# A change to a kernel

A Trainium2 kernel in raw Bass. Each change is traced through the code before it is run; then its result is given, and at the end why.

## The inputs

From the reference program:

~~~python
kernel_name = 'mk_flamingo_gated_d1_seqx_r2_c77b94'
~~~

The reference program's inputs, by name, type and shape:

~~~text
x: float32 [2, 2048, 512]
ctx_1024: float32 [2, 77, 512]
g_xattn: float32 [1]
g_ffn: float32 [1]
L0_xattn_Wq: float32 [512, 512]
L0_xattn_Wk: float32 [512, 512]
L0_xattn_Wv: float32 [512, 512]
L0_xattn_Wo: float32 [512, 512]
L0_ffn_w_gate: int32 [1536, 512]
L0_ffn_w_up: int32 [1536, 512]
L0_ffn_w_down: int32 [512, 1536]
~~~

## The kernel

This version passes the check below. Parts that the changes do not touch are left out, as marked.

~~~python
import concourse.bass as bass
from concourse import mybir
from contextlib import ExitStack
def flamingo_gated_block(
    nc: bass.Bass,
    x: bass.AP,
    ctx_t: bass.AP,
    g_xattn: bass.AP,
    g_ffn: bass.AP,
    wq_t: bass.AP,
    wk_t: bass.AP,
    wv_t: bass.AP,
# ... lines 13 to 18 left out
):
# ... lines 20 to 23 left out
    P = 128
    B, SQ, D = x.shape
    SK = ctx_t.shape[1] // B
    HID = w_gate_t.shape[1]
    H, HD = 16, 32
    SCALE = HD ** -0.5
    NEG = -1e9
    EPS = 1e-5
    W_SCALE = 1.0 / 127.0
    KD = D // P
    TT = 4
    TB = TT * P
    NB = B * SQ // TB
    BPB = SQ // TB
    HG = P // HD
    G = H // HG
    GK = HG * SK
    UH = H // 2
# ... lines 42 to 45 left out
    x_f = x.rearrange("b s d -> (b s) d").rearrange("(n t p) d -> n p t d", p=P, t=TT)
    out_f = out.rearrange("b s d -> (b s) d").rearrange("(n t p) d -> n p t d", p=P, t=TT)
    mid_f = x_mid.rearrange("(n t p) d -> n p t d", p=P, t=TT)
    def t_base(n):
        return 4 + 16 * n
    V_AT = 4 + 4
    M_Q1 = V_AT + 6
    def m_base(n):
        return M_Q1 + 4 + 12 * (n - 1) - (4 if isinstance(n, int) and n == NB else 0)
    def h_base(n):
        return 8 + 8 * (n - 1)
    T_P2 = t_base(NB - 1) + 12
    M_LAST = m_base(NB)
    M_P2 = M_LAST + 8
    H_LAST = h_base(NB - 1) + 4
    ctx = ExitStack()
    with ctx:
        def sb(name, shape, dt=f32, where=ctx):
            return where.enter_context(nc.sbuf_tensor(name, shape, dt))
        def sem(name):
            return ctx.enter_context(nc.semaphore(name))
# ... lines 67 to 70 left out
        gate_ffn = sb("gate_ffn", [P, 1])
        bn = sb("bn", [P, TT, 6])
        mv = sb("mv", [P, TT, 2])
        rstd = sb("rstd", [P, TT])
        nmean = sb("nmean", [P, TT])
        half = sb("half", [P, TT])
        mx = sb("mx", [P, 2, H])
        nmx = sb("nmx", [P, 2, UH])
        den = sb("den", [P, 2, H])
        rden = sb("rden", [P, 2, H])
        raw = sb("raw", [P, 3, KD, P * 2], i32)
        with ExitStack() as a1:
            wq = sb("wq", [P, 2, KD, D], f32r, a1)
            xT = sb("xT", [P, 2, KD, TB], f32r, a1)
            x_ln = sb("x_ln", [P, TT, D], f32, a1)
            wv_stage = sb("wv_stage", [P, KD, D], f32, a1)
        w_gu = sb("w_gu", [P, KD, 2 * HID], f32r)
        with ExitStack() as b1:
            qT = sb("qT", [P, 2, G, TB], f32r, b1)
            K = sb("K", [P, 2, B, G, GK], f32r, b1)
            e = sb("e", [P, 2, H, SK], f32, b1)
        with ExitStack() as b2:
            x2 = sb("x2", [P, 2, TT, D], f32, b2)
            xh = sb("xh", [P, TT, D], f32, b2)
            xT2 = sb("xT2", [P, 2, KD, TB], f32r, b2)
# ... lines 96 to 116 left out
        aT = sb("aT", [P, 2, G, TB], f32r)
        wo = sb("wo", [P, 2, KD, D], f32r)
        x_res = sb("x_res", [P, TT, D])
        psum = ctx.enter_context(nc.psum_tensor("psum", [P, 8, 512], f32))
        s_bank = [psum[:, 0:2, :], psum[:, 2:4, :]]
        t_bank = [psum[:, 4, :], psum[:, 5, :]]
        m_bank = [psum[:, 6, :], psum[:, 7, :]]
# ... lines 124 to 130 left out
        ctx_in, rep_in = sem("ctx_in"), sem("rep_in")
        w_hi = sem("w_hi")
# ... lines 133 to 139 stand in the diff
        rstd_ready = sem("rstd_ready")
        x_normed = sem("x_normed")
        dve_passed, pool_passed = sem("dve_passed"), sem("pool_passed")
        t_full, t_hi, t_free = sem("t_full"), sem("t_hi"), sem("t_free")
        m_full, m_hi, m_free = sem("m_full"), sem("m_hi"), sem("m_free")
        s0_full, s1_full = sem("s0_full"), sem("s1_full")
        mx0_done, mx1_done = sem("mx0_done"), sem("mx1_done")
        s0_shifted = sem("s0_shifted")
# ... lines 148 to 155 stand in the diff
        raw_used = sem("raw_used")
        x2_in = [sem(f"x2_in{i}") for i in range(2)]
        bn2_done, stats2_ready = sem("bn2_done"), sem("stats2_ready")
        var2_eps, rstd2_ready = sem("var2_eps"), sem("rstd2_ready")
        x2_normed = sem("x2_normed")
# ... lines 161 to 164 left out
        def raw_parts():
            gate = w_gate_t.rearrange("(k p) h -> p k h", p=P)
            up = w_up_t.rearrange("(k p) h -> p k h", p=P)
            down = w_down_t.rearrange("(k p) d -> p k d", p=P)
            parts = []
            for m in range(MH):
                c = slice(m * P, (m + 1) * P)
                parts.append(([(gate[:, :, c], slice(0, P)), (up[:, :, c], slice(P, 2 * P))],
                              w_gu[:, :, 2 * P * m:2 * P * (m + 1)]))
            for m in range(0, MH, 2):
                parts.append(([(down[:, m:m + 2, :], None)], w_d[:, m:m + 2, :]))
            return parts
        PARTS = raw_parts()
        block = ctx.enter_context(nc.Block())
        @block.sync
# ... lines 180 to 192 stand in the diff
                    sp.wait_ge(m_free, m_base(n) + 5 + t)
# ... lines 194 to 200 stand in the diff
            sp.dma_start(wv_stage[:, :, :], wv_t.rearrange("(k p) n -> p k n", p=P)).then_inc(wv_in, 16)
            ctx_p = ctx_t.rearrange("(k p) (b s) -> p k b s", p=P, b=B)
            for j in range(HG):
                for b in range(B):
                    sp.dma_start(ctx_rep[:, :, b, j * SK:(j + 1) * SK], ctx_p[:, :, b, :]).then_inc(rep_in, 16)
            sp.dma_start(wo_stage[:, :, :], wo_t.rearrange("(k p) n -> p k n", p=P)).then_inc(wo_in, 16)
# ... lines 207 to 216 stand in the diff
                srcs, _ = PARTS[i]
                for src, cols in srcs:
                    if cols is None:
                        dst = raw[:, i % 3].rearrange("p k c -> p (k c)").rearrange("p (m d) -> p m d", d=D)
# ... lines 221 to 239 stand in the diff
                    sp.wait_ge(m_free, M_P2 + 4 * n + t + 1)
                    sp.dma_start(out_f[n, :, t, :], x2[:, slot, t, :]).then_inc(out_done[slot], 16)
            with sp.Fori(0, NB // 2 - 1) as i:
                for s in range(2):
                    store(2 * i + s, s)
                    sp.wait_ge(out_done[s], 64 * i + 64)
                    load_mid(2 * i + s + 2, s)
            for s in range(2):
                store(NB - 2 + s, s)
            for s in range(2):
                sp.wait_ge(out_done[s], 64 * (NB // 2))
        @block.gpsimd
        def _(pool):
            steps = [0]
            def step(ins):
                steps[0] += 1
                ins.then_inc(const_step, 1)
                pool.wait_ge(const_step, steps[0])
            def select(t, pattern, base, channel, fill, op):
                step(nc.gpsimd.affine_select(out=t, in_=t, compare_op=op, fill=fill, base=base,
                                             pattern=pattern, channel_multiplier=channel))
            nc.gpsimd.memset(half[:, :], -0.5).then_inc(half_ready, 1)
            step(nc.gpsimd.memset(ident[:, :], 0.0))
            select(ident[:, :], [[-1, P]], 0, 1, 1.0, ALU.not_equal)
            def normalise(n):
                pool.wait_ge(stats_ready, 4 * n + 4)
                pool.sem_inc(pool_passed, 1)
                nc.gpsimd.tensor_scalar(rstd[:, :], mv[:, :, 1], 1.0, EPS, ALU.mult, ALU.add).then_inc(var_eps, 1)
                nc.gpsimd.tensor_scalar(nmean[:, :], mv[:, :, 0], -1.0, 0.0, ALU.mult, ALU.add).then_inc(var_eps, 1)
                pool.wait_ge(var_eps, 2 * n + 2)
                nc.gpsimd.tensor_tensor(rstd[:, :], rstd[:, :], half[:, :], ALU.pow).then_inc(rstd_ready, 1)
                pool.wait_ge(rstd_ready, n + 1)
                pool.sem_inc(pool_passed, 1)
                for t in range(TT):
# ... lines 274 to 283 stand in the diff
            select(k_mask[:, :, :], [[-HD, HG], [0, SK]], 0, 1, 0.0, ALU.is_ge)
            select(k_mask[:, :, :], [[HD, HG], [0, SK]], HD - 1, -1, 0.0, ALU.is_ge)
            step(nc.gpsimd.memset(v_mask[:, :, :, :], 1.0))
            for c in range(3):
                m = v_mask[:, c]
                select(m, [[-SK, HG], [0, HD]], CS[c], 1, 0.0, ALU.is_ge)
                select(m, [[SK, HG], [0, HD]], SK - 1 - CS[c], -1, 0.0, ALU.is_ge)
            select(v_mask[:, 2], [[0, HG], [0, HD]], -(2 * CH - CS[2]), 1, 0.0, ALU.is_ge)
# ... lines 292 to 306 stand in the diff
                got[i % 3] += 16 * len(srcs)
                pool.wait_ge(raw_in[i % 3], got[i % 3])
# ... lines 309 to 311 left out
                nc.gpsimd.tensor_copy(dst, src).then_inc(raw_used, 1)
            pool.wait_ge(m_full, m_base(NB - 1))
            for t in range(TT):
                probabilities(NB - 1, t)
                convert(t)
            for i in range(TT, MH):
                convert(i)
            pool.wait_ge(m_full, M_LAST + 4)
            def rstd2(n):
                pool.wait_ge(stats2_ready, 4 * n + 4)
                pool.sem_inc(pool_passed, 1)
                nc.gpsimd.tensor_scalar(rstd[:, :], mv[:, :, 1], 1.0, EPS, ALU.mult, ALU.add).then_inc(var2_eps, 1)
                pool.wait_ge(var2_eps, n + 1)
                nc.gpsimd.tensor_tensor(rstd[:, :], rstd[:, :], half[:, :], ALU.pow).then_inc(rstd2_ready, 1)
            def h_low(n, m):
                pool.wait_ge(h_hi, MH * n + m + 1)
                nc.gpsimd.tensor_tensor(hT[:, 1, m, :], hid[:, m % 2, :], hT[:, 0, m, :].bitcast(f32),
                                        ALU.subtract).then_inc(h_lo, 1)
            rstd2(0)
            left = list(range(MH, len(PARTS)))
            for m in range(MH):
                h_low(0, m)
                if left:
                    convert(left.pop(0))
                if m == 6:
                    rstd2(1)
            with pool.Fori(1, NB - 1) as n:
                for m in range(MH):
                    h_low(n, m)
                    if m == 6:
                        rstd2(n + 1)
            for m in range(MH):
                h_low(NB - 1, m)
        @block.scalar
        def _(act):
# ... lines 347 to 357 left out
            def t_high(i, slot, dst, src_rows=P):
                act.wait_ge(t_full, i + 1)
                src = t_bank[slot % 2][0:src_rows, :].rearrange("p (c n) -> p c n", c=4)
                nc.scalar.activation(dst, src, ACT.Copy).then_inc(t_hi, 1)
            def x_high(i, t, dst=None):
                t_high(i, t, (xT if dst is None else dst)[:, 0, :, t * P:(t + 1) * P])
            def p_high(n, t, r, at):
                t_high(t_base(n) + at, at, pT[0:CH, 0, 4 * r:4 * r + 4, t * P:(t + 1) * P], CH)
            def m_high(i, slot, dst):
                act.wait_ge(m_full, i + 1)
                nc.scalar.activation(dst, m_bank[slot % 2][:, :], ACT.Copy).then_inc(m_hi, 1)
            def exp0(n, t):
# ... lines 370 to 381 stand in the diff
            for m in range(G):
                for b in range(B):
                    i = B * m + b
                    kv_high(i, K[:, 0, b, m, :], k_full[:, i % 2].rearrange("p h k -> p (h k)"))
            for m in range(G):
# ... lines 387 to 440 stand in the diff
                nc.scalar.activation(th[:, m % 2, :], psum[:, 2 * (m % 2), :], ACT.Tanh, scale=0.5 * W_SCALE)\
# ... lines 442 to 445 left out
            def ffn(n, more):
# ... lines 447 to 451 left out
                if more:
                    for t in range(TT):
                        x_high(T_P2 + 4 * n + 4 + t, t, xT2)
            ffn(0, True)
            with act.Fori(1, NB - 1) as n:
                ffn(n, True)
            ffn(NB - 1, False)
# ... lines 459 to 465 stand in the diff
                nc.vector.bn_aggr(mv[:, t, :], bn[:, t, :]).then_inc(stats_ready, 1)
# ... lines 467 to 469 left out
            def t_low(i, slot, dst, hi, rows=P):
                dve.wait_ge(t_hi, i + 1)
                src = t_bank[slot % 2][0:rows, :].rearrange("p (c n) -> p c n", c=4)
                nc.vector.tensor_tensor(dst, src, hi.bitcast(f32), ALU.subtract).then_inc(t_free, 1)
            def x_low(i, t, of=None):
                of = xT if of is None else of
                c = slice(t * P, (t + 1) * P)
                t_low(i, t, of[:, 1, :, c], of[:, 0, :, c])
            def p_low(n, t, r, at):
                c = slice(t * P, (t + 1) * P)
                rr = slice(4 * r, 4 * r + 4)
                t_low(t_base(n) + at, at, pT[0:CH, 1, rr, c], pT[0:CH, 0, rr, c], CH)
            def m_low(hi_count, slot, dst, hi):
                dve.wait_ge(m_hi, hi_count)
                nc.vector.tensor_tensor(dst, m_bank[slot % 2][:, :], hi.bitcast(f32), ALU.subtract)\
                    .then_inc(m_free, 1)
            def v_low(n, m):
                m_low(h_base(n) + m + 1, m, aT[:, 1, m, :], aT[:, 0, m, :])
            def q_low(hi_count, m):
                m_low(hi_count, m, qT[:, 1, m, :], qT[:, 0, m, :])
            def unit(u):
                return s_bank[u][:, :, 0:GK].rearrange("p g (h k) -> p g h k", h=HG)
            def shift(n, t):
                dve.wait_ge(s0_full, 4 * n + t + 1)
                nc.vector.reduce_max(mx[:, t % 2, 0:UH], unit(0), AX.X).then_inc(mx0_done, 1)
                dve.wait_ge(mx0_done, 4 * n + t + 1)
                for g in range(2):
                    last = nc.vector.tensor_tensor(
                        e[:, t % 2, g * HG:(g + 1) * HG, :], unit(0)[:, g],
                        mx[:, t % 2, g * HG:(g + 1) * HG].unsqueeze(2).to_broadcast([P, HG, SK]), ALU.subtract)
                last.then_inc(s0_shifted, 1)
                dve.wait_ge(s1_full, 4 * n + t + 1)
                nc.vector.reduce_max(mx[:, t % 2, UH:H], unit(1), AX.X).then_inc(mx1_done, 1)
                dve.wait_ge(mx1_done, 4 * n + t + 1)
                nc.vector.tensor_scalar(nmx[:, t % 2, :], mx[:, t % 2, UH:H], -SCALE, None, ALU.mult)\
# ... lines 505 to 519 stand in the diff
                nc.vector.scalar_tensor_tensor(x_res[:, t, :], m_bank[t % 2][:, :], gate_t[:, 0:1], x_res[:, t, :],
                                               ALU.mult, ALU.add).then_inc(m_free, 1)
            for t in range(TT):
                stats(0, t)
            split_lo(1, wq[:, 1], wq_stage[:, :, :], wq[:, 0])
            for t in range(TT):
                x_low(t, t)
            dve.wait_ge(const_step, 5)
            for m in range(G):
                dve.wait_ge(m_full, m + 1)
                for b in range(B):
                    i = B * m + b
                    full = k_full[:, i % 2]
                    nc.vector.tensor_tensor(
                        full, m_bank[m % 2][:, b * SK:(b + 1) * SK].unsqueeze(1).to_broadcast([P, HG, SK]),
                        k_mask[:, :, :], ALU.mult).then_inc(kv_full, 1)
# ... lines 536 to 539 left out
                low.then_inc(m_free, 1)
            for m in range(G):
                q_low(m + 1, m)
            split_lo(2, wo[:, 1], wo_stage[:, :, :], wo[:, 0])
# ... lines 544 to 554 stand in the diff
                        i = G * B + c
                        dve.wait_ge(m_full, V_AT + c + 1)
                        nc.vector.tensor_tensor(
                            full, m_bank[c % 2][0:CH, :].rearrange("p (m n) -> p m n", m=G),
                            v_mask[0:CH, c % 3].rearrange("p h d -> p (h d)").unsqueeze(1).to_broadcast([CH, G, P]),
                            ALU.mult).then_inc(kv_full, 1)
                        dve.wait_ge(kv_full, i + 1)
                        dve.wait_ge(kv_hi, i + 1)
# ... lines 563 to 633 stand in the diff
                nc.vector.bn_stats(bn[:, t, :], x2[:, slot, t, :]).then_inc(bn2_done, 1)
                dve.wait_ge(bn2_done, 4 * n + t + 1)
                dve.sem_inc(dve_passed, 1)
                nc.vector.bn_aggr(mv[:, t, :], bn[:, t, :]).then_inc(stats2_ready, 1)
            def normalise2(n, slot):
                dve.wait_ge(rstd2_ready, n + 1)
                for t in range(TT):
                    nc.vector.tensor_scalar(xh[:, t, :], x2[:, slot, t, :], mv[:, t, 0:1], rstd[:, t:t + 1],
                                            ALU.subtract, ALU.mult).then_inc(x2_normed, 1)
            def hidden(n, m):
                dve.wait_ge(tanh_done, MH * n + m + 1)
                nc.vector.scalar_tensor_tensor(th[:, m % 2, :], th[:, m % 2, :], 1.0, psum[:, 2 * (m % 2), :],
                                               ALU.add, ALU.mult).then_inc(silu_done, 1)
# ... lines 647 to 650 left out
                else:
# ... lines 652 to 662 stand in the diff
                    if more and 2 <= m < 2 + TT:
# ... lines 664 to 678 stand in the diff
                ffn(2 * i + 1, 1, 16 * i + 32, True)
                ffn(2 * i + 2, 0, 16 * i + 32, True)
            ffn(NB - 1, 1, 0, False)
        @block.tensor
        def _(pe):
            def product(dst, terms):
                for j, (stat, mov) in enumerate(terms):
# ... lines 686 to 688 left out
            def t_wait(i, always=False):
                if always or not (isinstance(i, int) and i < 2):
                    pe.wait_ge(t_free, i - 1)
            def m_wait(i):
                if not (isinstance(i, int) and i < 2):
                    pe.wait_ge(m_free, i - 1)
            def transpose_x(i, t, normed, ready, src):
                pe.wait_ge(ready, normed)
                t_wait(i)
                for k in range(KD):
                    last = nc.tensor.transpose(t_bank[t % 2][:, k * P:(k + 1) * P], src[:, t, k * P:(k + 1) * P],
# ... lines 700 to 707 stand in the diff
                    g, c = divmod(4 * r + j, 3)
                    last = nc.tensor.transpose(t_bank[at % 2][0:CH, j * P:(j + 1) * P],
                                               rows[:, g * GK + CS[c]:g * GK + CS[c] + CH], ident[:, :])
                last.then_inc(t_full, 1)
            def query(i, m):
                m_wait(i)
# ... lines 714 to 721 stand in the diff
                        m = 2 * u + g
                        terms = [(qT[:, a, m, t * P:(t + 1) * P], K[:, c, b, m, :]) for a, c in CROSS]
                        if masked:
                            terms.append((ident[:, :], causal[:, :, :].rearrange("p h k -> p (h k)")))
                        last = product(s_bank[u][:, g, 0:GK], terms)
                    last.then_inc((s0_full, s1_full)[u], 1)
            def values(i, m, b, split):
                pe.wait_ge(t_free, split)
                m_wait(i)
                product(m_bank[m % 2][:, :],
                        [(V[0:CH, a, b, 3 * m + c, :], pT[0:CH, d, 3 * m + c, :]) for c in range(3) for a, d in CROSS]
                        ).then_inc(m_full, 1)
            def project(i, t):
                m_wait(i)
                product(m_bank[t % 2][:, :],
                        [(aT[:, a, m, t * P:(t + 1) * P], wo[:, c, m, :]) for m in range(G) for a, c in CROSS]
                        ).then_inc(m_full, 1)
            pe.wait_ge(const_step, 2)
            for t in range(TT):
                transpose_x(t, t, t + 1, x_normed, x_ln)
            pe.wait_ge(ctx_in, 16)
            pe.wait_ge(wk_in, 16)
            for m in range(G):
                m_wait(m)
                product(m_bank[m % 2][:, 0:B * SK],
                        [(wk_stage[:, k, m * P:(m + 1) * P], ctx_stage[:, k, :]) for k in range(KD)]
                        ).then_inc(m_full, 1)
            pe.wait_ge(w_split, 1)
            pe.wait_ge(t_free, 4)
            for m in range(G):
                query(4 + m, m)
            pe.wait_ge(consts_ready, 1)
# ... lines 754 to 761 stand in the diff
                    for c in range(3 * B):
                        m_wait(V_AT + c)
                        product(m_bank[c % 2][0:CH, :],
# ... lines 765 to 815 stand in the diff
                    step(b * BPB, b, b - 1, True, False, True)
                with pe.Fori(b * BPB + 1, (b + 1) * BPB - (b == B - 1)) as n:
                    step(n, b, b, False, False, True)
# ... lines 819 to 827 stand in the diff
                        pe.wait_ge(gu_free, MH * n + m - 1)
                else:
                    pe.wait_ge(gu_free, MH * n + m - 1)
                if weights is not None:
                    pe.wait_ge(raw_used, weights)
                for j in range(2):
                    c = (2 * m + j) * P
                    last = product(psum[:, 2 * (m % 2) + j, :],
                                   [(w_gu[:, k, c:c + P], xT2[:, a, k, :]) for k in range(KD) for a in range(2)])
                last.then_inc(gu_full, 1)
            def down(n, t):
                m_wait(M_P2 + 4 * n + t)
                terms = [(hT[:, a, m, t * P:(t + 1) * P], w_d[:, m, :]) for m in range(MH) for a in range(2)]
                for j, (stat, mov) in enumerate(terms):
                    if t == 0 and j % 2 == 0:
                        pe.wait_ge(h_lo, MH * n + j // 2 + 1)
                    last = nc.tensor.matmul(m_bank[t % 2][:, :], stat, mov, start=(j == 0), stop=(j == len(terms) - 1))
                last.then_inc(m_full, 1)
            def ffn(n, more, first=False):
# ... lines 847 to 861 stand in the diff
            ffn(NB - 1, False)
# ... lines 863 to 886 left out
~~~

## The check

Each version is built for the chip and then run in the instruction-level simulator with its race detector on. The run must end, and the outputs must be finite and agree with the reference within bounds. A version can fail by a data race, a semaphore race, a deadlock, NaN or inf, wrong values, a read of memory that it has not written, or a refusal by the build. The simulator fills memory that was never written with NaN and refuses most reads of bytes that still belong to an earlier tile.

## Change 1, to the kernel above

~~~diff
--- before.py
+++ after.py
@@ -133,7 +133,7 @@
         w_split = sem("w_split")
         kv_full = sem("kv_full")
         kv_hi = sem("kv_hi")
-        x_in = sem("x_in")
+        x_in = [sem(f"x_in{t}") for t in range(TT)]
         bn_done = sem("bn_done")
         stats_ready = sem("stats_ready")
         var_eps = sem("var_eps")
@@ -148,8 +148,8 @@
         nmx_ready = sem("nmx_ready")
         exp0_done, exp1_done = sem("exp0_done"), sem("exp1_done")
         sum_done = sem("sum_done")
-        rden_ready = sem("rden_ready")
-        p_ready = sem("p_ready")
+        rden0_ready, rden1_ready = sem("rden0_ready"), sem("rden1_ready")
+        p0_ready, p1_ready = sem("p0_ready"), sem("p1_ready")
         res_in = [sem(f"res_in{t}") for t in range(TT)]
         mid_out = [sem(f"mid_out{t}") for t in range(TT)]
         raw_in = [sem(f"raw_in{i}") for i in range(3)]
@@ -180,13 +180,16 @@
         def _(sp):
             def load_x(n, first=False):
                 if not first:
-                    sp.wait_ge(t_full, t_base(n - 2) + 10)
-                sp.dma_start(x_ln[:, :, :], x_f[n]).then_inc(x_in, 16)
-            def residual(n, first=False, between={}):
+                    sp.wait_ge(t_full, t_base(n - 2) + 4)
+                for t in range(TT):
+                    sp.dma_start(x_ln[:, t, :], x_f[n, :, t, :]).then_inc(x_in[t], 16)
+            def residual(n, first=False, ahead=False, between={}):
                 for t in range(TT):
                     if not first:
                         sp.wait_ge(mid_out[t], 16 * (n - 1))
                     sp.dma_start(x_res[:, t, :], x_f[n - 1, :, t, :]).then_inc(res_in[t], 16)
+                if ahead:
+                    load_x(n + 2)
                 for i in between.get(-1, []):
                     fetch(i)
                 for t in range(TT):
@@ -194,7 +197,7 @@
                     sp.dma_start(mid_f[n - 1, :, t, :], x_res[:, t, :]).then_inc(mid_out[t], 16)
                     for i in between.get(t, []):
                         fetch(i)
-            sp.dma_start(x_ln[:, :, :], x_f[0]).then_inc(x_in, 16)
+            load_x(0, first=True)
             sp.dma_start(wq_stage[:, :, :], wq_t.rearrange("(k p) n -> p k n", p=P)).then_inc(wq_in, 16)
             sp.dma_start(ctx_stage[:, :, :], ctx_t.rearrange("(k p) n -> p k n", p=P)).then_inc(ctx_in, 16)
             sp.dma_start(wk_stage[:, :, :], wk_t.rearrange("(k p) n -> p k n", p=P)).then_inc(wk_in, 16)
@@ -207,10 +210,10 @@
             sp.wait_ge(t_full, 4)
             load_x(1, first=True)
             load_x(2)
-            residual(1, first=True)
-            with sp.Fori(2, NB - 1) as n:
-                load_x(n + 1)
-                residual(n)
+            residual(1, first=True, ahead=True)
+            with sp.Fori(2, NB - 2) as n:
+                residual(n, ahead=True)
+            residual(NB - 2)
             def fetch(i):
                 if i >= 3:
                     sp.wait_ge(raw_used, i - 2)
@@ -221,19 +224,16 @@
                     else:
                         dst = raw[:, i % 3, :, cols]
                     sp.dma_start(dst, src).then_inc(raw_in[i % 3], 16)
+            def load_mid(n, slot):
+                sp.dma_start(x2[:, slot], mid_f[n]).then_inc(x2_in[slot], 16)
             for i in range(3):
                 fetch(i)
             residual(NB - 1, between={1: [3], 3: [4]})
-            residual(NB, between={-1: [5, 6]})
-            def load_mid(n, slot):
-                sp.dma_start(x2[:, slot], mid_f[n]).then_inc(x2_in[slot], 16)
-            for t in range(TT):
-                sp.wait_ge(mid_out[t], 16 * NB)
-            sp.wait_ge(p_ready, 4 * NB)
-            sp.wait_ge(t_full, T_P2)
+            sp.wait_ge(s1_full, 4 * NB)
             load_mid(0, 0)
             load_mid(1, 1)
-            for i in range(7, len(PARTS)):
+            residual(NB, between={-1: [5, 6], 1: [7], 3: [8]})
+            for i in range(9, len(PARTS)):
                 fetch(i)
             def store(n, slot):
                 for t in range(TT):
@@ -274,10 +274,12 @@
                     nc.gpsimd.tensor_scalar(x_ln[:, t, :], x_ln[:, t, :], nmean[:, t:t + 1], rstd[:, t:t + 1],
                                             ALU.add, ALU.mult).then_inc(x_normed, 1)
             def probabilities(n, t):
-                pool.wait_ge(rden_ready, 4 * n + t + 1)
-                nc.gpsimd.tensor_tensor(e[:, t % 2], e[:, t % 2],
-                                        rden[:, t % 2, :].unsqueeze(2).to_broadcast([P, H, SK]),
-                                        ALU.mult).then_inc(p_ready, 1)
+                for u, (rden_ready, p_ready) in enumerate(((rden0_ready, p0_ready), (rden1_ready, p1_ready))):
+                    hs = slice(u * UH, (u + 1) * UH)
+                    pool.wait_ge(rden_ready, 4 * n + t + 1)
+                    nc.gpsimd.tensor_tensor(e[:, t % 2, hs], e[:, t % 2, hs],
+                                            rden[:, t % 2, hs].unsqueeze(2).to_broadcast([P, UH, SK]),
+                                            ALU.mult).then_inc(p_ready, 1)
             pool.wait_ge(half_ready, 1)
             normalise(0)
             step(nc.gpsimd.memset(k_mask[:, :, :], 1.0))
@@ -292,15 +294,16 @@
             step(nc.gpsimd.memset(causal[:, :, :], 0.0))
             nc.gpsimd.affine_select(out=causal[:, :, :], in_=causal[:, :, :], compare_op=ALU.is_ge, fill=NEG, base=0,
                                     pattern=[[0, HG], [-1, SK]], channel_multiplier=1).then_inc(consts_ready, 1)
-            probabilities(0, 0)
             normalise(1)
-            for t in range(1, TT):
+            for t in range(TT):
                 probabilities(0, t)
-            with pool.Fori(1, NB - 1) as n:
-                probabilities(n, 0)
-                normalise(n + 1)
-                for t in range(1, TT):
+            normalise(2)
+            with pool.Fori(1, NB - 2) as n:
+                for t in range(TT):
                     probabilities(n, t)
+                normalise(n + 2)
+            for t in range(TT):
+                probabilities(NB - 2, t)
             got = [0, 0, 0]
             def convert(i):
                 srcs, dst = PARTS[i]
@@ -370,12 +373,14 @@
                 act.wait_ge(s0_shifted, 4 * n + t + 1)
                 nc.scalar.activation(e[:, t % 2, 0:UH, :], e[:, t % 2, 0:UH, :], ACT.Exp, scale=SCALE)\
                     .then_inc(exp0_done, 1)
-            def exp1(n, t):
+            def exp1(n, t, between=None):
                 act.wait_ge(nmx_ready, 4 * n + t + 1)
                 for h in range(UH):
                     last = nc.scalar.activation(
                         e[:, t % 2, UH + h, :], s_bank[1][:, h // HG, (h % HG) * SK:(h % HG + 1) * SK], ACT.Exp,
                         bias=nmx[:, t % 2, h:h + 1], scale=SCALE, accum_out=den[:, t % 2, UH + h:UH + h + 1])
+                    if h == UH // 2 - 1 and between is not None:
+                        between()
                 last.then_inc(exp1_done, 1)
             for t in range(TT):
                 x_high(t, t)
@@ -387,54 +392,56 @@
                 m_high(4 + m, m, qT[:, 0, m, :])
             split_hi(16, wo_in, wo[:, 0], wo_stage[:, :, :])
             def step(n, values, query):
+                pt_at = 4 if query else 0
+                def p(t, r):
+                    p_high(n, t, r, pt_at + 3 * t + r)
                 exp0(n, 0)
                 if values == "first":
                     for c in range(3 * B):
                         kv_high(G * B + c, V[0:CH, 0, c // 3, :, :].rearrange("p (m c) n -> p m c n", c=3)[:, :, c % 3, :],
                                 v_full[0:CH, c % 2])
                     exp1(n, 0)
+                    for t in range(TT):
+                        x_high(t_base(n) + t, t)
                 else:
-                    m_high(m_base(n), 0, aT[:, 0, 0, :])
-                    exp1(n, 0)
-                    for m in range(1, G):
+                    def weighted(m):
                         m_high(m_base(n) + m, m, aT[:, 0, m, :])
+                        if query:
+                            x_high(t_base(n) + m, m)
+                    weighted(0)
+                    exp1(n, 0, lambda: weighted(1))
+                    weighted(2)
+                    weighted(3)
                 for t in (1, 2):
+                    p(t - 1, 0)
                     exp0(n, t)
-                    p_high(n, t - 1, 0, 3 * t - 3)
+                    p(t - 1, 1)
                     exp1(n, t)
-                    p_high(n, t - 1, 1, 3 * t - 2)
-                    p_high(n, t - 1, 2, 3 * t - 1)
-                at = 6
-                if query:
-                    for t in range(3):
-                        x_high(t_base(n) + 6 + t, t)
+                    p(t - 1, 2)
+                q_at = (m_base(n) + 8) if values != "first" else M_Q1
+                def q(m):
+                    if query:
+                        m_high(q_at + m, m, qT[:, 0, m, :])
+                p(2, 0)
                 exp0(n, 3)
-                if query:
-                    x_high(t_base(n) + 9, 3)
-                    at = 10
-                exp1(n, 3)
-                q_at = (m_base(n) + 8) if values != "first" else M_Q1
-                p_high(n, 2, 0, at)
-                if query:
-                    m_high(q_at, 0, qT[:, 0, 0, :])
-                p_high(n, 2, 1, at + 1)
-                if query:
-                    m_high(q_at + 1, 1, qT[:, 0, 1, :])
-                p_high(n, 2, 2, at + 2)
-                if query:
-                    m_high(q_at + 2, 2, qT[:, 0, 2, :])
-                p_high(n, 3, 0, at + 3)
-                p_high(n, 3, 1, at + 4)
-                if query:
-                    m_high(q_at + 3, 3, qT[:, 0, 3, :])
-                p_high(n, 3, 2, at + 5)
+                p(2, 1)
+                exp1(n, 3, lambda: q(0))
+                p(2, 2)
+                q(1)
+                q(2)
+                p(3, 0)
+                q(3)
+                p(3, 1)
+                p(3, 2)
             step(0, "first", True)
             with act.Fori(1, NB - 1) as n:
                 step(n, "loop", True)
             step(NB - 1, "loop", False)
             for m in range(G):
                 m_high(M_LAST + m, m, aT[:, 0, m, :])
-            for t in range(TT):
+                if m >= 2:
+                    x_high(T_P2 + m - 2, m - 2, xT2)
+            for t in (2, 3):
                 x_high(T_P2 + t, t, xT2)
             def tanh_gate(n, m):
                 act.wait_ge(gu_full, MH * n + m + 1)
@@ -459,7 +466,7 @@
         @block.vector
         def _(dve):
             def stats(n, t):
-                dve.wait_ge(x_in, 16 * n + 16) if t == 0 else None
+                dve.wait_ge(x_in[t], 16 * n + 16)
                 nc.vector.bn_stats(bn[:, t, :], x_ln[:, t, :]).then_inc(bn_done, 1)
                 dve.wait_ge(bn_done, 4 * n + t + 1)
                 dve.sem_inc(dve_passed, 1)
@@ -505,15 +512,17 @@
                     .then_inc(nmx_ready, 1)
             def slot_free(n, t, query):
                 if t >= 2:
-                    dve.wait_ge(t_full, t_base(n) + 3 * (t - 1))
+                    dve.wait_ge(t_full, t_base(n) + (4 if query else 0) + 3 * (t - 1))
                 else:
                     dve.wait_ge(t_full, t_base(n) - 3 + 3 * t)
-            def denominators(n, t):
+            def denominator0(n, t):
                 dve.wait_ge(exp0_done, 4 * n + t + 1)
                 nc.vector.reduce_sum(den[:, t % 2, 0:UH], e[:, t % 2, 0:UH, :], AX.X).then_inc(sum_done, 1)
                 dve.wait_ge(sum_done, 4 * n + t + 1)
+                nc.vector.reciprocal(rden[:, t % 2, 0:UH], den[:, t % 2, 0:UH]).then_inc(rden0_ready, 1)
+            def denominator1(n, t):
                 dve.wait_ge(exp1_done, 4 * n + t + 1)
-                nc.vector.reciprocal(rden[:, t % 2, :], den[:, t % 2, :]).then_inc(rden_ready, 1)
+                nc.vector.reciprocal(rden[:, t % 2, UH:H], den[:, t % 2, UH:H]).then_inc(rden1_ready, 1)
             def residual(n, t):
                 dve.wait_ge(m_full, m_base(n) + 5 + t)
                 dve.wait_ge(res_in[t], 16 * n)
@@ -544,11 +553,21 @@
             dve.wait_ge(gates_tanh, 1)
             nc.vector.tensor_scalar(gate_ffn[:, :], gate_t[:, 1:2], 0.5 * W_SCALE ** 3, None, ALU.mult)\
                 .then_inc(gate_ready, 1)
-            def step(n, values, query):
-                slot = (lambda t: None) if values == "first" else (lambda t: slot_free(n, t, query))
-                slot(0)
+            def step(n, values, query, ahead):
+                first = values == "first"
+                pt_at = 4 if query else 0
+                def p(t, r):
+                    p_low(n, t, r, pt_at + 3 * t + r)
+                def res(t):
+                    if not first:
+                        residual(n, t)
+                def st(t):
+                    if ahead:
+                        stats(n + 2, t)
+                if not first:
+                    slot_free(n, 0, query)
                 shift(n, 0)
-                if values == "first":
+                if first:
                     dve.wait_ge(consts_ready, 1)
                     for c in range(3 * B):
                         full = v_full[0:CH, c % 2]
@@ -563,71 +582,66 @@
                         lo, hi = (V[0:CH, q, c // 3].rearrange("p (m c) n -> p m c n", c=3)[:, :, c % 3, :]
                                   for q in (1, 0))
                         nc.vector.tensor_tensor(lo, full, hi.bitcast(f32), ALU.subtract).then_inc(m_free, 1)
+                    denominator0(n, 0)
+                    denominator1(n, 0)
                     for t in range(TT):
-                        stats(n + 1, t)
-                    denominators(n, 0)
+                        x_low(t_base(n) + t, t)
                 else:
                     for m in range(G):
                         v_low(n, m)
                         if query:
-                            stats(n + 1, m)
+                            x_low(t_base(n) + m, m)
+                        if m == 0:
+                            denominator0(n, 0)
                         if m == 1:
-                            denominators(n, 0)
-                slot(1)
+                            denominator1(n, 0)
+                    slot_free(n, 1, query)
                 shift(n, 1)
-                p_low(n, 0, 0, 0)
-                p_low(n, 0, 1, 1)
-                if values != "first":
-                    residual(n, 0)
-                p_low(n, 0, 2, 2)
-                denominators(n, 1)
-                if values != "first":
-                    residual(n, 1)
+                p(0, 0)
+                denominator0(n, 1)
+                p(0, 1)
+                res(0)
+                denominator1(n, 1)
+                p(0, 2)
+                st(0)
+                res(1)
                 slot_free(n, 2, query)
                 shift(n, 2)
-                p_low(n, 1, 0, 3)
-                p_low(n, 1, 1, 4)
-                if values != "first":
-                    residual(n, 2)
-                p_low(n, 1, 2, 5)
-                if query:
-                    x_low(t_base(n) + 6, 0)
-                denominators(n, 2)
-                if values != "first":
-                    residual(n, 3)
-                at = 6
-                if query:
-                    x_low(t_base(n) + 7, 1)
-                    x_low(t_base(n) + 8, 2)
-                    at = 10
+                p(1, 0)
+                denominator0(n, 2)
+                p(1, 1)
+                res(2)
+                denominator1(n, 2)
+                p(1, 2)
+                st(1)
+                res(3)
                 slot_free(n, 3, query)
                 shift(n, 3)
-                if query:
-                    x_low(t_base(n) + 9, 3)
-                q_at = (h_base(n) + 5) if values != "first" else 5
-                p_low(n, 2, 0, at)
-                if query:
-                    q_low(q_at, 0)
-                p_low(n, 2, 1, at + 1)
-                denominators(n, 3)
-                if query:
-                    q_low(q_at + 1, 1)
-                p_low(n, 2, 2, at + 2)
-                if query:
-                    q_low(q_at + 2, 2)
-                p_low(n, 3, 0, at + 3)
-                p_low(n, 3, 1, at + 4)
-                if query:
-                    q_low(q_at + 3, 3)
-                p_low(n, 3, 2, at + 5)
-            step(0, "first", True)
-            with dve.Fori(1, NB - 1) as n:
-                step(n, "loop", True)
-            step(NB - 1, "loop", False)
-            for m in range(G):
-                m_low(H_LAST + m + 1, m, aT[:, 1, m, :], aT[:, 0, m, :])
+                q_at = (h_base(n) + 5) if not first else 5
+                def q(m):
+                    if query:
+                        q_low(q_at + m, m)
+                p(2, 0)
+                denominator0(n, 3)
+                p(2, 1)
+                st(2)
+                q(0)
+                denominator1(n, 3)
+                p(2, 2)
+                st(3)
+                q(1)
+                q(2)
+                p(3, 0)
+                q(3)
+                p(3, 1)
+                p(3, 2)
             for t in range(TT):
-                residual(NB, t)
+                stats(1, t)
+            step(0, "first", True, True)
+            with dve.Fori(1, NB - 2) as n:
+                step(n, "loop", True, True)
+            step(NB - 2, "loop", True, False)
+            step(NB - 1, "loop", False, False)
             def stats2(n, slot, t, arrived):
                 if t == 0:
                     dve.wait_ge(x2_in[slot], arrived)
@@ -652,11 +666,10 @@
                     dve.wait_ge(h_lo, MH * n + m - 1)
                 nc.vector.tensor_tensor(hid[:, m % 2, :], th[:, m % 2, :], psum[:, 2 * (m % 2) + 1, :], ALU.mult)\
                     .then_inc(gu_free, 1)
-            def result(n, slot):
-                for t in range(TT):
-                    dve.wait_ge(m_full, M_P2 + 4 * n + t + 1)
-                    nc.vector.scalar_tensor_tensor(x2[:, slot, t, :], m_bank[t % 2][:, :], gate_ffn[:, 0:1],
-                                                   x2[:, slot, t, :], ALU.mult, ALU.add).then_inc(m_free, 1)
+            def result(n, slot, t):
+                dve.wait_ge(m_full, M_P2 + 4 * n + t + 1)
+                nc.vector.scalar_tensor_tensor(x2[:, slot, t, :], m_bank[t % 2][:, :], gate_ffn[:, 0:1],
+                                               x2[:, slot, t, :], ALU.mult, ALU.add).then_inc(m_free, 1)
             def ffn(n, slot, arrived, more):
                 for m in range(MH):
                     hidden(n, m)
@@ -664,15 +677,29 @@
                         stats2(n + 1, 1 - slot, m - 2, arrived)
                     if more and m == 8:
                         normalise2(n + 1, 1 - slot)
-                if more:
-                    for t in range(TT):
+                for t in (0, 1):
+                    if more:
                         x_low(T_P2 + 4 * n + 4 + t, t, xT2)
-                result(n, slot)
+                result(n, slot, 0)
+                for t in (2, 3):
+                    if more:
+                        x_low(T_P2 + 4 * n + 4 + t, t, xT2)
+                for t in range(1, TT):
+                    result(n, slot, t)
             for t in range(TT):
                 stats2(0, 0, t, 16)
-            normalise2(0, 0)
-            for t in range(TT):
-                x_low(T_P2 + t, t, xT2)
+            for m in range(G):
+                m_low(H_LAST + m + 1, m, aT[:, 1, m, :], aT[:, 0, m, :])
+                if m == 0:
+                    normalise2(0, 0)
+                if m >= 2:
+                    x_low(T_P2 + m - 2, m - 2, xT2)
+            residual(NB, 0)
+            x_low(T_P2 + 2, 2, xT2)
+            residual(NB, 1)
+            x_low(T_P2 + 3, 3, xT2)
+            residual(NB, 2)
+            residual(NB, 3)
             dve.wait_ge(gate_ready, 1)
             ffn(0, 0, 16, True)
             with dve.Fori(0, NB // 2 - 1) as i:
@@ -700,8 +727,8 @@
                                                ident[:, :])
                 last.then_inc(t_full, 1)
             def transpose_p(n, t, r, at):
-                if r == 0:
-                    pe.wait_ge(p_ready, 4 * n + t + 1)
+                if r < 2:
+                    pe.wait_ge((p0_ready, p1_ready)[r], 4 * n + t + 1)
                 t_wait(t_base(n) + at)
                 rows = e[:, t % 2].rearrange("p h k -> p (h k)")
                 for j in range(4):
@@ -714,8 +741,10 @@
                 product(m_bank[m % 2][:, :],
                         [(wq[:, a, k, m * P:(m + 1) * P], xT[:, c, k, :]) for k in range(KD) for a, c in CROSS]
                         ).then_inc(m_full, 1)
-            def scores(n, t, b, masked):
+            def scores(n, t, b, masked, rows=None):
                 for u in range(2):
+                    if rows is not None:
+                        pe.wait_ge(m_free, rows[u])
                     if not (isinstance(n, int) and n == 0 and t == 0):
                         pe.wait_ge((s0_shifted, exp1_done)[u], 4 * n + t)
                     for g in range(2):
@@ -754,8 +783,19 @@
             def step(n, b, b_before, masked, first, more):
                 base = None if first else m_base(n)
                 q_at = M_Q1 if first else base + 8
-                pe.wait_ge(m_free, 8 if first else (m_base(n)))
-                scores(n, 0, b, masked)
+                pt_at = 4 if more else 0
+                def p(t, r):
+                    transpose_p(n, t, r, pt_at + 3 * t + r)
+                def xt(t):
+                    if more:
+                        transpose_x(t_base(n) + t, t, 4 * n + 5 + t, x_normed, x_ln)
+                def o(t):
+                    if not first:
+                        project(base + 4 + t, t)
+                def q(m):
+                    if more:
+                        query(q_at + m, m)
+                scores(n, 0, b, masked, (8, 8) if first else (m_base(n) - 2, m_base(n)))
                 if first:
                     pe.wait_ge(wv_in, 16)
                     pe.wait_ge(rep_in, 16 * HG * B)
@@ -765,51 +805,39 @@
                                 [(ctx_rep[:, k, c // 3, CS[c % 3]:CS[c % 3] + CH], wv_stage[:, k, :])
                                  for k in range(KD)]).then_inc(m_full, 1)
                     pe.wait_ge(w_split, 2)
+                    for t in range(TT):
+                        xt(t)
                 else:
                     for m in range(G):
                         values(base + m, m, b_before, t_base(n) - 2 + min(m, 2))
+                        xt(m)
                 scores(n, 1, b, False)
-                transpose_p(n, 0, 0, 0)
-                transpose_p(n, 0, 1, 1)
+                p(0, 0)
+                p(0, 1)
                 if not first:
                     pe.wait_ge(m_free, base + 4)
-                    project(base + 4, 0)
-                transpose_p(n, 0, 2, 2)
-                if not first:
-                    project(base + 5, 1)
+                o(0)
+                p(0, 2)
+                o(1)
                 scores(n, 2, b, False)
-                transpose_p(n, 1, 0, 3)
-                transpose_p(n, 1, 1, 4)
-                if not first:
-                    project(base + 6, 2)
-                transpose_p(n, 1, 2, 5)
-                at = 6
+                p(1, 0)
+                p(1, 1)
+                o(2)
+                p(1, 2)
+                o(3)
+                scores(n, 3, b, False)
+                p(2, 0)
+                p(2, 1)
                 if more:
-                    transpose_x(t_base(n) + 6, 0, 4 * n + 5, x_normed, x_ln)
-                if not first:
-                    project(base + 7, 3)
-                if more:
-                    transpose_x(t_base(n) + 7, 1, 4 * n + 6, x_normed, x_ln)
-                    transpose_x(t_base(n) + 8, 2, 4 * n + 7, x_normed, x_ln)
-                scores(n, 3, b, False)
-                if more:
-                    transpose_x(t_base(n) + 9, 3, 4 * n + 8, x_normed, x_ln)
-                    at = 10
-                transpose_p(n, 2, 0, at)
-                if more:
-                    pe.wait_ge(t_free, t_base(n) + 10)
-                    query(q_at, 0)
-                transpose_p(n, 2, 1, at + 1)
-                if more:
-                    query(q_at + 1, 1)
-                transpose_p(n, 2, 2, at + 2)
-                if more:
-                    query(q_at + 2, 2)
-                transpose_p(n, 3, 0, at + 3)
-                transpose_p(n, 3, 1, at + 4)
-                if more:
-                    query(q_at + 3, 3)
-                transpose_p(n, 3, 2, at + 5)
+                    pe.wait_ge(t_free, t_base(n) + 4)
+                q(0)
+                p(2, 2)
+                q(1)
+                q(2)
+                p(3, 0)
+                q(3)
+                p(3, 1)
+                p(3, 2)
             step(0, 0, 0, True, True, True)
             for b in range(B):
                 if b:
@@ -819,9 +847,13 @@
             step(NB - 1, B - 1, B - 1, False, False, False)
             for m in range(G):
                 values(M_LAST + m, m, B - 1, T_P2 - 2 + min(m, 2))
+            for t in (0, 1):
+                transpose_x(T_P2 + t, t, t + 1, x2_normed, xh)
             pe.wait_ge(m_free, M_LAST + 4)
             for t in range(TT):
                 project(M_LAST + 4 + t, t)
+                if t < 2:
+                    transpose_x(T_P2 + 2 + t, 2 + t, 3 + t, x2_normed, xh)
             def gate_up(n, m, weights=None):
                 if m < 2:
                     if not (isinstance(n, int) and n == 0):
@@ -847,15 +879,18 @@
                 pe.wait_ge(t_free, T_P2 + 4 * n + 4)
                 for m in range(MH):
                     gate_up(n, m, m + 1 if first else None)
-                if more:
-                    for t in range(TT):
+                def xt(t):
+                    if more:
                         transpose_x(T_P2 + 4 * n + 4 + t, t, 4 * n + 5 + t, x2_normed, xh)
+                xt(0)
+                xt(1)
                 if first:
                     pe.wait_ge(raw_used, len(PARTS))
-                for t in range(TT):
+                down(n, 0)
+                xt(2)
+                xt(3)
+                for t in range(1, TT):
                     down(n, t)
-            for t in range(TT):
-                transpose_x(T_P2 + t, t, t + 1, x2_normed, xh)
             ffn(0, True, True)
             with pe.Fori(1, NB - 1) as n:
                 ffn(n, True)
~~~

### Trace

1. The diff in order.
 - Semaphores: `x_in` becomes four; `rden_ready` and `p_ready` split into halves 0 and 1.
 - sync: `load_x` loads per `t`, two blocks ahead, waiting on `t_base(n - 2) + 4`; `residual` gets `ahead`; `load_mid(0,0)` and `load_mid(1,1)` move before `residual(NB)` behind `s1_full >= 4*NB`; the `mid_out >= 16*NB`, `p_ready` and `t_full >= T_P2` waits go.
 - gpsimd: `probabilities` in two halves of `e`; `normalise(n+2)` after the four probabilities.
 - scalar: `exp1` takes a `between`; x transposes move to places 0..3 of a step, p to 4..15; two `xT2` highs sit among the last `aT` highs.
 - vector: `stats` per `t`, two blocks ahead; split denominators; reordered step; the tail becomes `stats2`, then `m_low` with `normalise2(0, 0)` after m=0, then residuals mixed with `x_low`.
 - tensor: `transpose_p` waits per half; `scores` gets `rows`; reordered step; x2 transposes mixed into the last projections and downs.

2. Loads of `x_ln`. `t_base(0)=4`, so `load_x(2)` waits `t_full >= 8`: four transposes of block 0 and four of block 1, now places 4..7. `load_x(3)`, inside `residual(1)`, waits `t_base(1)+4 = 24`, the end of block 2's transposes. The last is `load_x(NB-1)` from `n = NB-3`. `stats(n+2)` runs to `n = NB-3` and Pool's `normalise(n + 2)` to the same `n`, so the counts `16*n+16` and `4*n+4` match. Can `stats(n+2)` overwrite `mv` while Pool still reads it for n+1? The vector queue first runs the four `x_low` of block n+1, which follow `t_hi`, the PE transposes and `x_normed`. Ordered.

3. Halved probabilities. With UH = 8 and HG = 4, half 0 holds groups 0 and 1. `divmod(4*r+j, 3)` gives r=0 groups 0,0,0,1; r=1 groups 1,1,2,2; r=2 groups 2,3,3,3. PE waits for p0 at r=0 and p1 at r=1, so each read is covered. `rden` slot reuse: at t=2 `slot_free` waits `t_base(n)+4+3`, after p(0,2). At t=3 it waits for p(1,2). At t=0 and t=1 it waits for the previous block's last six transposes. These lines close slot reuse.

4. Middle step, circular waits. PE: values(0), xt(0), values(1), xt(1), and so on. ACT: `weighted(0)`, then `exp1` with `weighted(1)` inside. values(1) needs `m_free >= base` and xt(1) needs `t_free >= t_base(n)`, both left from the previous block, so `exp1` can finish. DVE's `denominator1` stands after `v_low(1)` and `x_low(1)`, which need only ACT work inside that `exp1`. No circle. For `exp1(n, 3, lambda: q(0))`, query(0) waits `m_free >= base+7`, given by `res(2)`, which DVE issues before shift(3). No circle either.

5. Scores before all q are low. `rows = (m_base(n)-2, m_base(n))`: unit 0 uses m=0,1 of `qT`, freed at `m_base(n)-2`; unit 1 uses m=2,3. Covered.

6. Early `load_mid`. `x2` is 2*4*512*4 = 16384 bytes per partition, the size of `qT`, the first tensor of the other scope at that place. The last reader of `qT` is the final scores, and `s1_full >= 4*NB` counts it. The DRAM rows of blocks 0 and 1 were stored by `residual(1)` and `residual(2)`, and `residual(NB-1)` waits `mid_out >= 16*(NB-2)`, which covers both for NB of at least 4.
 Who waits for `mid_f[NB-1]`? `residual(NB)` stores it, and the removed `mid_out >= 16*NB` was the only printed wait for that count. `load_mid(NB-1, 1)` comes much later on the same queue, and the Trainium skill's DMA page says that two DMAs on one queue are not ordered in completion. That is a possible DRAM race, late in the run.

7. Tail, vector side. In order:
 `stats2(0, 0, t)` for four t; then for m=0 `m_low(H_LAST + 1, ...)`, giving `m_free = M_LAST + 1`; then `normalise2(0, 0)`, whose first line is `dve.wait_ge(rstd2_ready, n + 1)`, that is 1. `m_low` for m=1 stands behind that wait.
 M_LAST agrees with the counts: the last step has no queries, so it ends at `m_base(NB-1)+8 = M_Q1+12*(NB-1)`, which equals `m_base(NB)` with its -4.

8. Who raises `rstd2_ready`? Only Pool's `rstd2`, and the first call is `rstd2(0)`. Ahead of it on Pool's queue stands the unchanged line `pool.wait_ge(m_full, M_LAST + 4)`. So Pool needs four products past M_LAST, which are the four `values(M_LAST + m, ...)`.

9. Can PE deliver the fourth? `values` calls `m_wait(i)`, which is `pe.wait_ge(m_free, i - 1)`.
 - m=0: needs M_LAST-1, present; `m_full` reaches M_LAST+1.
 - m=1: needs M_LAST, present; M_LAST+2.
 - m=2: needs M_LAST+1, given by `m_low` m=0; M_LAST+3.
 - m=3: needs M_LAST+2, which only `m_low` m=1 gives.
 DVE is stopped in `normalise2` for `rstd2_ready`; Pool is stopped for `m_full >= M_LAST+4` with M_LAST+3 reached; PE is stopped for `m_free >= M_LAST+2` with M_LAST+1 reached.

10. Could another increment break the circle? `m_full` is raised only by PE, in order, and everything after values(3) stands behind it. On printed lines `m_free` is raised by DVE alone: `m_low`, `residual`, `result` and the k and v lows, all in that one queue. ACT can go on to `m_high(M_LAST+2)`, but that raises `m_hi`, not `m_free`. SP's `residual(NB)` stores wait on `m_free` too and raise neither. Before the change `normalise2` followed all four `m_low` calls, so Pool's wait was met. The circle DVE, Pool, PE stands on every schedule.

11. Remaining places. `xT2` highs at m=2 follow transposes of `xh` that PE never reaches. The phase 2 order (x transposes around `down(n, 0)`) keeps one t order on the three engines, but lies behind the stop. The new reciprocals and halved tensor ops use the same memories and engines as the old ones, so operand legality gives no refusal.

12. Weighing. The read of `mid_f[NB-1]` from step 6 lies in the phase 2 loop, which is never reached, since the first `ffn` needs the `xh` of the stopped `normalise2`. The circular wait of steps 7 to 10 is certain and comes first. The run is forecast to stop at the end of the attention phase, with vector, GPSIMD and tensor engines waiting on one another.

Verdict before the run: it deadlocks (chance of passing: 3 in 100).

### Result

The version deadlocked.

~~~text
DeadlockException: Deadlock detected!
simulate(): machine quiescent with 49 timeline(s) still parked — deadlock:
  core 0 I-1117: parked on SemWait { wait: SyncWait { sync_type: semaphore, id: 127, ant_name: Some("t_full"), wait_mode: sem_ge_imm, wait_value: Some(129), wait_reg: None }, receive_overhead_ns: 8 }
  core 0 I-2080: parked on SemWait { wait: SyncWait { sync_type: semaphore, id: 163, ant_name: Some("rstd2_ready"), wait_mode: sem_ge_imm, wait_value: Some(1), wait_reg: None }, receive_overhead_ns: 7 }
[cut]
~~~

## Trying a fix

The message parks one timeline on `t_full` 129, which is `x_high(T_P2, 0, xT2)` if NB is 8, and one on `rstd2_ready` 1, which is `normalise2(0, 0)`; Pool's row falls in the cut part or is not named. Steps 7 to 10 give the circle through `pool.wait_ge(m_full, M_LAST + 4)`. A second one stands ahead of it: `between` puts `fetch(7)` behind `m_free >= M_LAST + 6`, raised by `residual(NB, 1)`, which follows `normalise2(0, 0)`. With MH above 8, as `m == 8` implies, `convert(7)` precedes `rstd2(0)`. Moving `normalise2` to m=1 would leave that circle. `rstd2(0)` therefore goes ahead of `convert(4)` and the `m_full` wait, which still guards the later writes. The removed `mid_out >= 16 * NB` wait is restored ahead of `load_mid(NB - 1, 1)`, for the doubt of step 6.

~~~diff
--- before.py
+++ after.py
@@ -236,4 +236,6 @@
             for i in range(9, len(PARTS)):
                 fetch(i)
+            for t in range(TT):
+                sp.wait_ge(mid_out[t], 16 * NB)
             def store(n, slot):
                 for t in range(TT):
@@ -318,7 +320,4 @@
                 probabilities(NB - 1, t)
                 convert(t)
-            for i in range(TT, MH):
-                convert(i)
-            pool.wait_ge(m_full, M_LAST + 4)
             def rstd2(n):
                 pool.wait_ge(stats2_ready, 4 * n + 4)
@@ -332,4 +331,7 @@
                                         ALU.subtract).then_inc(h_lo, 1)
             rstd2(0)
+            for i in range(TT, MH):
+                convert(i)
+            pool.wait_ge(m_full, M_LAST + 4)
             left = list(range(MH, len(PARTS)))
             for m in range(MH):
~~~

`rstd2(0)` now needs only `stats2_ready` 4, so `load_mid(0, 0)`, which follows `fetch(4)` and its `raw_used >= 2`; four converts precede it. Vector then frees the banks, and `fetch(7)` finds `raw_used` 5 after `convert(4)`. The restored waits order the last store before its load. Tile memory and counts stay unchanged. The risk is a race in the second phase, hidden by the stop, or in the left-out memory overlays; the printed orders agree, so a pass is likely. Chance of passing: 84 in 100.

The patched version passed the check.

The pass confirms that both circles are gone, though it does not show which holder stopped Pool first. The patch cures the deadlock and keeps every part of the change but the removal of the `mid_out >= 16 * NB` waits; the `m_full` wait still guards the later work. The `mid_out` waits, not tested alone, order the last store before its load, but also hold back the first `store` calls; just ahead of the last `load_mid` they would suffice. The patched version was not run on a chip.

## Why change 1 failed

The rule comes from the code: no wait on an in-order queue may depend on work queued behind itself, on that queue or through another. Before the change `normalise2(0, 0)` stood after all four `m_low` calls and the last residuals, so neither the `m_full` wait nor `fetch(7)` could depend on it. Per the Trainium skill, engines run their own streams and meet only through semaphores, so a chip would hang too (not run).

The trace in hindsight. Steps 7 to 10 hold as a circle and decided the verdict: `rstd2(0)` behind `m_full >= M_LAST+4`, the fourth product behind `m_free >= M_LAST+2`, and `m_low` m=1 behind `normalise2`. They passed over the `convert` calls ahead of that `m_full` wait. With MH above 8, Pool stops at `convert(7)` before it reaches the wait that step 9 names. Step 9 is therefore false where it says that Pool is stopped for `m_full >= M_LAST+4`, and a repair that only let the fourth product through would not have been enough.

Step 6 rests partly on left-out lines for the scope layout. Its other doubt, the read of `mid_f[NB-1]` with no wait for its store, was never put to a run in the failing version, since the stop came first. The patched version waits for `mid_out` at 16*NB before that load. By the skill's DMA page a later read is not ordered after an earlier write on one queue.

To carry over. When a wait is moved earlier on one engine's queue, list everything that the instruction that raises it is itself queued behind on its own engine, waits inside helper calls included, and check that none of that needs work now standing after the moved wait.
